# A change to a kernel

A Trainium2 kernel in Tile. Each change is traced through the code before it is run; then its result is given, and at the end why.

## The inputs

From the reference program:

~~~python
kernel_name = 'mk_adj_resnorm_d1_adj_256_054488'
def setup_inputs(seed: int = 0):
    np.random.seed(seed)
    _w = jnp.asarray
    def _rec_inputs():
        import jax
        import jax.numpy as jnp
        _gk = jax.random.key(seed)
        x = -7.109e-05 + 0.9999 * jax.random.normal(jax.random.fold_in(_gk, 1), (8, 2048, 256), jnp.float32)
        _a = jax.random.bernoulli(jax.random.fold_in(_gk, 2), 0.00390625, (2048, 2048))
        _a = jnp.logical_or(_a, jnp.swapaxes(_a, -1, -2))
        _a = jnp.logical_or(_a, jnp.eye(2048, dtype=bool))
        adj = _a.astype(jnp.int32)
        return x, adj
    x, adj = _rec_inputs()
    def _L0_gnn_setup():
        import jax, jax.numpy as jnp
        import numpy as np
        EPS = 1e-05
        def _layernorm(x, g, b):
            mu = jnp.mean(x, axis=-1, keepdims=True)
            var = jnp.mean(jnp.square(x - mu), axis=-1, keepdims=True)
            return (x - mu) * jax.lax.rsqrt(var + EPS) * g + b
        key = jax.random.key(seed)
        ks = jax.random.split(key, 8)
        F, N, C, H = (4096, 64, 256, 8)
        x = jax.random.normal(ks[0], (F, N, C), dtype=jnp.float32)
        adj = jax.random.randint(ks[1], (N, N), 0, 2, dtype=jnp.int32)
        adj = jnp.maximum(adj, jnp.eye(N, dtype=jnp.int32))
        s = 1.0 / np.sqrt(C)
        w_qkv = jax.random.normal(ks[2], (C, 3 * C), dtype=jnp.float32) * s
        w1 = jax.random.normal(ks[3], (C, C), dtype=jnp.float32) * s
        b1 = jnp.zeros((C,), dtype=jnp.float32)
        w2 = jax.random.normal(ks[4], (C, C), dtype=jnp.float32) * s
        b2 = jnp.zeros((C,), dtype=jnp.float32)
        ln1_g = jnp.ones((C,), jnp.float32)
        ln1_b = jnp.zeros((C,), jnp.float32)
        ln2_g = jnp.ones((C,), jnp.float32)
        ln2_b = jnp.zeros((C,), jnp.float32)
        return {'x': x, 'adj': adj, 'w_qkv': w_qkv, 'ln1_g': ln1_g, 'ln1_b': ln1_b, 'ln2_g': ln2_g, 'ln2_b': ln2_b, 'w1': w1, 'b1': b1, 'w2': w2, 'b2': b2}
    _L0_gnn_all = _L0_gnn_setup()
    _L0_gnn_in = {k: v for k, v in _L0_gnn_all.items() if k in ('w_qkv', 'ln1_g', 'ln1_b', 'ln2_g', 'ln2_b', 'w1', 'b1', 'w2', 'b2', )}
    del _L0_gnn_all
    return {
        "x": x,
        "adj": adj,
        "L0_gnn_w_qkv": _L0_gnn_in["w_qkv"],
        "L0_gnn_ln1_g": _L0_gnn_in["ln1_g"],
        "L0_gnn_ln1_b": _L0_gnn_in["ln1_b"],
        "L0_gnn_ln2_g": _L0_gnn_in["ln2_g"],
        "L0_gnn_ln2_b": _L0_gnn_in["ln2_b"],
        "L0_gnn_w1": _L0_gnn_in["w1"],
        "L0_gnn_b1": _L0_gnn_in["b1"],
        "L0_gnn_w2": _L0_gnn_in["w2"],
        "L0_gnn_b2": _L0_gnn_in["b2"],
    }
~~~

## The kernel

This version passes the check below.

~~~python
import math
from collections import deque
from contextlib import ExitStack
import concourse.bass as bass
import concourse.tile as tile
from concourse import mybir
from concourse._compat import with_exitstack
from concourse.masks import make_identity
F32 = mybir.dt.float32
BF16 = mybir.dt.bfloat16
I32 = mybir.dt.int32
F8 = mybir.dt.float8e5
AF = mybir.ActivationFunctionType
ALU = mybir.AluOpType
AX = mybir.AxisListType
P = 128
H = 8
D = 32
CH = 512
EPS = 1e-5
SUM_MIN = 1e-25
SUM_MAX = 1e19
BANK, TURNED = -1, -2
MASKED = -57344.0
BIG = 2.0 ** 64
LOWEST = -3.0e38
def stats(nc, small, t, mhalf):
    st = small.tile([P, nc.vector.BN_STATS_DIM], F32, name="st")
    nc.vector.bn_stats(st, t)
    mv = small.tile([P, nc.vector.BN_AGGR_DIM], F32, name="mv")
    nc.vector.bn_aggr(mv, st)
    rs = small.tile([P, 1], F32, name="rs")
    nc.gpsimd.tensor_scalar(rs, mv[:, 1:2], EPS, 1.0, op0=ALU.add, op1=ALU.mult)
    nc.gpsimd.tensor_tensor(rs, rs, mhalf, ALU.pow)
    return mv, rs
def normalize(nc, dst, t, mv, rs):
    nc.vector.tensor_scalar(dst, t, mv[:, 0:1], rs, op0=ALU.subtract, op1=ALU.mult)
@with_exitstack
def fast_path(ctx, tc, cst, x, adj, out, RS):
    nc = tc.nc
    F, N, C = x.shape
    NCK, TPC, MB = N // CH, CH // P, N // P
    dp = ctx.enter_context(tc.tile_pool(name="dp", bufs=1, space=bass.MemoryType.DRAM))
    mkp = ctx.enter_context(tc.tile_pool(name="mkp", bufs=2))
    ld = ctx.enter_context(tc.tile_pool(name="ld", bufs=3))
    kp = ctx.enter_context(tc.tile_pool(name="kp", bufs=2 * NCK + 2))
    qp = ctx.enter_context(tc.tile_pool(name="qp", bufs=NCK + 1))
    vp = ctx.enter_context(tc.tile_pool(name="vp", bufs=2 * NCK + 2))
    pp = ctx.enter_context(tc.tile_pool(name="pp", bufs=10))
    work = ctx.enter_context(tc.tile_pool(name="work", bufs=1))
    yp = ctx.enter_context(tc.tile_pool(name="yp", bufs=2))
    op = ctx.enter_context(tc.tile_pool(name="op", bufs=1))
    small = ctx.enter_context(tc.tile_pool(name="small", bufs=4))
    ps_s = [ctx.enter_context(tc.tile_pool(name=f"ps_s{i}", bufs=1, space=bass.MemoryType.PSUM)) for i in range(3)]
    ps_x = [ctx.enter_context(tc.tile_pool(name=f"ps_x{i}", bufs=1, space=bass.MemoryType.PSUM)) for i in range(2)]
    ctx.enter_context(tc.manual_schedule())
    ident, identb, wqkv, w1s, w2s = cst["ident"], cst["identb"], cst["wqkv"], cst["w1s"], cst["w2s"]
    state = {"pair": 0, "side": None, "turn": 0, "turned": False}
    def score_pair():
        i = state["pair"]
        state["pair"] = (i + 1) % 3
        return ps_s[i].tile([P, 2, CH], F32, name=f"s{i}")
    def bank(dt=F32):
        shape = [P, CH] if dt == F32 else [P, 2, CH]
        if state["side"] is not None:
            i = 1 - state["side"]
            return ps_x[i].tile(shape, dt, name=f"x{i}")
        i = state["turn"]
        state["turn"] = (i + 1) % 5
        pool = ps_s[i] if i < 3 else ps_x[i - 3]
        return pool.tile(shape, dt, name=f"s{i}" if i < 3 else f"x{i - 3}")
    MD = dp.tile([NCK, P, MB, CH], F8, name="md")
    MK = {}
    def turn_mask(qc, mc):
        if mc == 0:
            MK[0, qc] = mkp.tile([P, MB, CH], F8, name="mask")
        cv = ld.tile([P, TPC, CH], BF16, name="in")
        for half in range(2):
            t = ld.tile([P, 2, CH], I32, name="in")
            q0 = qc * CH + half * 2 * P
            nc.sync.dma_start(t, adj[q0:q0 + 2 * P, mc * CH:(mc + 1) * CH].rearrange("(j p) m -> p j m", p=P))
            nc.vector.tensor_scalar(cv[:, 2 * half:2 * half + 2, :], t, 0.0, MASKED, op0=ALU.is_le, op1=ALU.mult)
            yield 1
        yield 1
        for half in range(2):
            yield BANK
            ps = bank(BF16)
            for r in range(2):
                for j in range(TPC):
                    rr = 2 * half + r
                    nc.tensor.transpose(ps[:, r, j * P:(j + 1) * P], cv[:, j, rr * P:(rr + 1) * P], identb)
            nc.scalar.copy(MK[0, qc][:, mc * TPC + 2 * half:mc * TPC + 2 * half + 2, :], ps, saturate=False)
        if mc == NCK - 1:
            nc.sync.dma_start(MD[qc], MK[0, qc])
    def load_mask(f, qc):
        MK[f, qc] = mkp.tile([P, MB, CH], F8, name="mask")
        nc.sync.dma_start(MK[f, qc], MD[qc])
    QT, KT, V = {}, {}, {}
    def project(f, c):
        xc = ld.tile([P, TPC, C], F32, name="in")
        nc.sync.dma_start(xc, x[f, c * CH:(c + 1) * CH, :].rearrange("(j p) c -> p j c", p=P))
        yield 3
        yield TURNED
        state["turned"] = True
        xT = work.tile([P, 2, CH], F32, name="turned")
        for a in range(2):
            yield BANK
            ps = bank()
            for j in range(TPC):
                nc.tensor.transpose(ps[:, j * P:(j + 1) * P], xc[:, j, a * P:(a + 1) * P], ident)
            nc.scalar.copy(xT[:, a, :], ps)
        yield 1
        for store, pool, name, k0 in ((KT, kp, "kT", C), (QT, qp, "qT", 0)):
            if store is QT:
                QT[f, c] = pool.tile([P, 2, CH], F32, name=name)
            for g in range(2):
                if store is KT:
                    KT[f, c, g] = pool.tile([P, CH], F32, name=name)
                yield BANK
                ps = bank()
                for a in range(2):
                    nc.tensor.matmul(ps, wqkv[:, a, k0 + g * P:k0 + (g + 1) * P], xT[:, a, :],
                                     start=(a == 0), stop=(a == 1))
                nc.scalar.copy(KT[f, c, g] if store is KT else QT[f, c][:, g, :], ps)
        for g in range(2):
            yield BANK
            v = vp.tile([P, TPC, P], F32, name="v")
            ps = bank()
            for j in range(TPC):
                for a in range(2):
                    nc.tensor.matmul(ps[:, j * P:(j + 1) * P], xT[:, a, j * P:(j + 1) * P],
                                     wqkv[:, a, 2 * C + g * P:2 * C + (g + 1) * P], start=(a == 0), stop=(a == 1))
            nc.scalar.copy(v, ps.rearrange("p (j c) -> p j c", c=P))
            V[f, c, g] = v
        state["turned"] = False
    PT, O, OT, RC = {}, {}, {}, {}
    def scores(item):
        f, qc, g, mb = item
        pt = PT[item] = pp.tile([P, 4, CH], F32, name="p")
        ps2 = [score_pair() for _ in range(2)]
        for half in (1, 0):
            for j in range(2):
                r = D * (2 * half + j)
                nc.tensor.matmul(ps2[half][:, j, :], KT[f, mb // TPC, g][r:r + D, (mb % TPC) * P:(mb % TPC + 1) * P],
                                 QT[f, qc][r:r + D, g, :], start=True, stop=True)
        for half, ps in enumerate(ps2):
            nc.vector.tensor_tensor(pt[:, 2 * half:2 * half + 2, :], ps,
                                    MK[f, qc][:, mb, None, :].to_broadcast([P, 2, CH]), ALU.add)
        nc.scalar.activation(pt, pt, AF.Exp, scale=1.0 / math.sqrt(D))
    LAST = MB - 1
    def values(item):
        f, qc, g, mb = item
        grp = (f, qc, g)
        if mb == 0:
            i = state["side"]
            O[grp] = ps_x[i].tile([P, CH], F32, name=f"x{i}")
        for h in range(4):
            r = D * h
            nc.tensor.matmul(O[grp][r:r + D, :], V[f, mb // TPC, g][:, mb % TPC, r:r + D], PT[item][:, h, :],
                             start=(mb == 0), stop=(mb == LAST))
        if mb == LAST:
            OT[grp] = op.tile([P, CH], F32, name=f"oT{g}")
            nc.scalar.copy(OT[grp], O.pop(grp))
    POOLED = (0, 3, 5, 8, 10, 12, 14)
    MOVED = ((1, 4, 7, 11), (2, 6, 9, 13))
    SUM = 4
    def add_up(item):
        f, qc, g, mb = item
        for chain in MOVED:
            if mb in chain[1:]:
                nc.gpsimd.dma_start(PT[f, qc, g, chain[0]], PT.pop(item), accum_op=ALU.add)
        if mb in POOLED[1:]:
            first = PT[f, qc, g, POOLED[0]]
            nc.gpsimd.tensor_tensor(first, first, PT.pop(item), ALU.add)
    def norm(t):
        mv = small.tile([P, TPC, nc.vector.BN_AGGR_DIM], F32, name="mv")
        for j in range(TPC):
            st = small.tile([P, nc.vector.BN_STATS_DIM], F32, name="st")
            nc.vector.bn_stats(st, t[:, j, :])
            nc.vector.bn_aggr(mv[:, j, :], st)
            if j % 2:
                yield 1
        rs = small.tile([P, TPC], F32, name="rs")
        nc.gpsimd.tensor_scalar(rs, mv[:, :, 1], EPS, 1.0, op0=ALU.add, op1=ALU.mult)
        nc.gpsimd.tensor_tensor(rs, rs, cst["mhalf"], ALU.pow)
        nb = small.tile([P, TPC], F32, name="nb")
        nc.gpsimd.tensor_tensor(nb, mv[:, :, 0], rs, ALU.mult)
        nc.gpsimd.tensor_scalar(nb, nb, -1.0, 1.0, op0=ALU.mult, op1=ALU.mult)
        yield 2
        for j in range(TPC):
            nc.scalar.activation(t[:, j, :], t[:, j, :], AF.Identity, bias=nb[:, j:j + 1], scale=rs[:, j:j + 1])
        yield 1
    def rows(v):
        return v[:, None, :].to_broadcast([P, TPC, C])
    def denominator(f, qc, g):
        grp = (f, qc, g)
        terms = [PT.pop((f, qc, g, LAST))] + [PT.pop((f, qc, g, chain[0])) for chain in MOVED + (POOLED,)]
        yield BANK
        ps = bank()
        for n, term in enumerate(terms):
            for h in range(4):
                r = D * h
                nc.tensor.matmul(ps[r:r + D, :], cst["ones"], term[:, h, :], start=(n == 0), stop=(n == 3))
        dT = op.tile([P, CH], F32, name="dT")
        nc.scalar.copy(dT, ps)
        yield 1
        yield BANK
        ps = bank()
        for j in range(TPC):
            nc.tensor.transpose(ps[:, j * P:(j + 1) * P], dT[:, j * P:(j + 1) * P], ident)
        if g == 0:
            RC[f, qc] = op.tile([P, TPC, H], F32, name="rc")
        rc = RC[f, qc]
        den = ps.rearrange("p (j c) -> p j c", c=P)[:, :, ::D]
        nc.vector.reciprocal(rc[:, :, 4 * g:4 * g + 4], den)
        nc.vector.tensor_tensor(RS[:, 0], RS[:, 0], den, ALU.add)
        nc.vector.tensor_tensor(RS[:, 1], RS[:, 1], den, ALU.min)
        if g == 1:
            start(items.index((f, qc, g, LAST)) + SUM + 2, tail(f, qc), urgent=True)
    def tail(f, qc):
        rc = RC.pop((f, qc))
        xin = x[f, qc * CH:(qc + 1) * CH, :].rearrange("(j p) c -> p j c", p=P)
        y = yp.tile([P, TPC, C], F32, name="y")
        for gg in range(2):
            oT = OT.pop((f, qc, gg))
            yield BANK
            ps = bank()
            for j in range(TPC):
                nc.tensor.transpose(ps[:, j * P:(j + 1) * P], oT[:, j * P:(j + 1) * P], ident)
            nc.vector.tensor_tensor(y[:, :, gg * P:(gg + 1) * P].rearrange("p j (h d) -> p j h d", d=D),
                                    ps.rearrange("p (j h d) -> p j h d", h=4, d=D),
                                    rc[:, :, 4 * gg:4 * gg + 4, None].to_broadcast([P, TPC, 4, D]), ALU.mult)
        yield 1
        nc.gpsimd.dma_start(y, xin, accum_op=ALU.add)
        yield 5
        yield from norm(y)
        yield TURNED
        state["turned"] = True
        yT = work.tile([P, 2, CH], F32, name="turned")
        for a in range(2):
            yield BANK
            ps = bank()
            for j in range(TPC):
                nc.tensor.transpose(ps[:, j * P:(j + 1) * P], y[:, j, a * P:(a + 1) * P], ident)
            nc.scalar.activation(yT[:, a, :], ps, AF.Identity, bias=cst["be1c"][:, a:a + 1], scale=cst["g1c"][:, a:a + 1])
        yield 1
        nc.gpsimd.tensor_tensor(y, y, rows(cst["g1r"]), ALU.mult)
        nc.gpsimd.tensor_tensor(y, y, rows(cst["be1b2r"]), ALU.add)
        hT = work.tile([P, 2, CH], F32, name="hT")
        for d in range(2):
            yield BANK
            ps = bank()
            for a in range(2):
                nc.tensor.matmul(ps, w1s[:, a, d * P:(d + 1) * P], yT[:, a, :], start=(a == 0), stop=(a == 1))
            nc.scalar.activation(hT[:, d, :], ps, AF.Relu, bias=cst["b1s"][:, d:d + 1], scale=1.0)
        state["turned"] = False
        yield 1
        z = y
        for jj in range(0, TPC, 2):
            yield BANK
            ps = bank()
            for j in range(jj, jj + 2):
                for d in range(2):
                    nc.tensor.matmul(ps[:, (j - jj) * C:(j - jj + 1) * C], hT[:, d, j * P:(j + 1) * P], w2s[:, d, :],
                                     start=(d == 0), stop=(d == 1))
            nc.vector.tensor_tensor(z[:, jj:jj + 2, :], ps.rearrange("p (b c) -> p b c", c=C), z[:, jj:jj + 2, :], ALU.add)
        yield 1
        yield from norm(z)
        nc.gpsimd.tensor_tensor(z, z, rows(cst["g2r"]), ALU.mult)
        nc.gpsimd.tensor_tensor(z, z, rows(cst["be2r"]), ALU.add)
        nc.gpsimd.dma_start(z, xin, accum_op=ALU.add)
        yield 7
        yield from norm(z)
        nc.sync.dma_start(out[f, qc * CH:(qc + 1) * CH, :].rearrange("(j p) c -> p j c", p=P), z)
    fill = []
    def start(t, gen, urgent=False):
        fill.insert(0 if urgent else len(fill), [t, gen, 1])
    def advance(t, banks):
        for e in list(fill):
            while e[0] <= t:
                if e[2] == BANK:
                    if not banks:
                        break
                    banks -= 1
                elif e[2] == TURNED and state["turned"]:
                    break
                e[2] = next(e[1], None)
                if e[2] is None:
                    fill.remove(e)
                    break
                if e[2] > 0:
                    e[0] = t + e[2]
    def mask_ahead(qc):
        for mc in range(NCK):
            yield from turn_mask(qc, mc)
    items = [(f, qc, g, mb) for f in range(F) for qc in range(NCK) for g in range(2) for mb in range(MB)]
    LEAD = 2
    AHEAD = [(NCK - 2, 0, MB // 2), (NCK - 1, 0, MB // 2), (NCK - 1, 1, 0), (NCK - 1, 1, MB // 2)]
    for c in range(NCK):
        for _ in project(0, c):
            pass
        for _ in turn_mask(0, c):
            pass
    state["side"] = 0
    for k in range(LEAD):
        scores(items[k])
    for t, (f, qc, g, mb) in enumerate(items):
        if mb == 0 and t:
            state["side"] = 1 - state["side"]
        if f == 0 and g == 0 and mb == 0 and qc + 1 < NCK:
            start(t, mask_ahead(qc + 1))
        if g == 1 and mb == 0 and (f or qc == NCK - 1) and (f + 1 < F or qc + 1 < NCK):
            load_mask(f + (qc + 1) // NCK, (qc + 1) % NCK)
        if f + 1 < F and (qc, g, mb) in AHEAD:
            start(t, project(f + 1, AHEAD.index((qc, g, mb))))
        if mb:
            hurry = (g, qc) == (1, NCK - 1) or (f and g == qc == 0 and mb < MB // 2)
            advance(t, 2 if hurry and mb % 2 else 1)
        if t + LEAD < len(items):
            nf, _, ng, nmb = items[t + LEAD]
            t0 = t
            while (nf, nmb // TPC, 1) not in V:
                advance(t0, 1)
                t0 += 1
            scores(items[t + LEAD])
        values(items[t])
        add_up(items[t])
        if mb == LAST:
            start(t + SUM, denominator(f, qc, g), urgent=True)
    t = len(items)
    while fill:
        t += 1
        advance(t, 1)
@with_exitstack
def general_path(ctx, tc, cst, x, adj, out):
    nc = tc.nc
    F, N, C = x.shape
    NT, NCK, TPC = N // P, N // CH, CH // P
    keep = ctx.enter_context(tc.tile_pool(name="gkeep", bufs=1))
    wk = ctx.enter_context(tc.tile_pool(name="gwork", bufs=1))
    small = ctx.enter_context(tc.tile_pool(name="gsmall", bufs=2))
    psp = ctx.enter_context(tc.tile_pool(name="gps", bufs=2, space=bass.MemoryType.PSUM))
    ident = cst["ident"]
    wqkv, w1s, w2s = cst["wqkv"], cst["w1s"], cst["w2s"]
    qsel = keep.tile([P, 2], F32, name="qsel")
    for i in range(4):
        for par in range(2):
            nc.gpsimd.memset(qsel[i * D:(i + 1) * D, par:par + 1], 1.0 / math.sqrt(D) / BIG if i % 2 == par else 0.0)
    KT = keep.tile([P, 2, N], F32, name="gk")
    QT = keep.tile([P, 2, N], F32, name="gq")
    V = keep.tile([P, NT, C], F32, name="gv")
    with tc.For_i(0, F, 1) as f:
        for c in range(NCK):
            xc = wk.tile([P, TPC, C], F32, name="gx")
            nc.sync.dma_start(xc, x[bass.ds(f, 1), c * CH:(c + 1) * CH, :].rearrange("o (j p) c -> p (o j) c", p=P))
            xT = wk.tile([P, 2, CH], F32, name="gxT")
            ps = psp.tile([P, 2, CH], F32, name="g")
            for a in range(2):
                for j in range(TPC):
                    nc.tensor.transpose(ps[:, a, j * P:(j + 1) * P], xc[:, j, a * P:(a + 1) * P], ident)
            nc.scalar.copy(xT, ps)
            for dst, k0 in ((KT, C), (QT, 0)):
                ps = psp.tile([P, 2, CH], F32, name="g")
                for g in range(2):
                    for a in range(2):
                        nc.tensor.matmul(ps[:, g, :], wqkv[:, a, k0 + g * P:k0 + (g + 1) * P], xT[:, a, :],
                                         start=(a == 0), stop=(a == 1))
                nc.scalar.copy(dst[:, :, c * CH:(c + 1) * CH], ps)
            ps = psp.tile([P, 2, CH], F32, name="g")
            psv = ps.rearrange("p a (b c) -> p (a b) c", c=C)
            for j in range(TPC):
                for a in range(2):
                    nc.tensor.matmul(psv[:, j, :], xT[:, a, j * P:(j + 1) * P], wqkv[:, a, 2 * C:],
                                     start=(a == 0), stop=(a == 1))
            nc.scalar.copy(V[:, c * TPC:(c + 1) * TPC, :], psv)
        with tc.For_i(0, N, P) as n0:
            xs = wk.tile([P, C], F32, name="gxs")
            nc.sync.dma_start(xs, x[bass.ds(f, 1), bass.ds(n0, P), :].rearrange("o p c -> p (o c)"))
            ai = wk.tile([P, N], I32, name="gai")
            nc.sync.dma_start(ai, adj[bass.ds(n0, P), :])
            adjs = wk.tile([P, N], F32, name="gadj")
            nc.vector.tensor_scalar(adjs, ai, 0.0, -1.0, op0=ALU.is_le, op1=ALU.mult)
            q = wk.tile([P, 2, P], F32, name="gqn")
            nc.vector.tensor_copy(q, QT[:, :, bass.ds(n0, P)])
            qz = wk.tile([P, 2, 2, P], F32, name="gqz")
            for par in range(2):
                nc.vector.tensor_scalar(qz[:, :, par, :], q, qsel[:, par:par + 1], None, op0=ALU.mult)
            y = wk.tile([P, C], F32, name="gy")
            for h in range(H):
                g, i = divmod(h, 4)
                j, par = divmod(i, 2)
                sm = wk.tile([P, N], F32, name="gsm")
                mx = small.tile([P, NCK], F32, name="gmx")
                for mc in range(NCK):
                    ps = psp.tile([P, CH], F32, name="g")
                    nc.tensor.matmul(ps, qz[64 * j:64 * j + 64, g, par, :],
                                     KT[64 * j:64 * j + 64, g, mc * CH:(mc + 1) * CH], start=True, stop=True)
                    nc.vector.tensor_tensor_reduce(
                        out=sm[:, mc * CH:(mc + 1) * CH], in0=ps, in1=adjs[:, mc * CH:(mc + 1) * CH], scale=BIG,
                        scalar=LOWEST, op0=ALU.add, op1=ALU.max, accum_out=mx[:, mc:mc + 1])
                nb = small.tile([P, 1], F32, name="gnb")
                nc.vector.tensor_reduce(nb, mx, AX.X, ALU.max, negate=True)
                sums = small.tile([P, 1], F32, name="gsum")
                nc.scalar.activation(sm, sm, AF.Exp, bias=nb, scale=1.0, accum_out=sums)
                rsum = small.tile([P, 1], F32, name="grs")
                nc.vector.reciprocal(rsum, sums)
                o = psp.tile([P, D], F32, name="go")
                for mc in range(NCK):
                    pt = psp.tile([P, TPC, P], F32, name="g")
                    for r in range(TPC):
                        nc.tensor.transpose(pt[:, r, :], sm[:, mc * CH + r * P:mc * CH + (r + 1) * P], ident)
                    pts = wk.tile([P, TPC, P], F32, name="gpt")
                    nc.scalar.copy(pts, pt)
                    for r in range(TPC):
                        m = mc * TPC + r
                        nc.tensor.matmul(o, pts[:, r, :], V[:, m, h * D:(h + 1) * D], start=(m == 0), stop=(m == NT - 1))
                nc.vector.tensor_scalar(y[:, h * D:(h + 1) * D], o, rsum, None, op0=ALU.mult)
            nc.vector.tensor_tensor(y, y, xs, ALU.add)
            mv, rs = stats(nc, small, y, cst["mhalf"][:, 0:1])
            normalize(nc, y, y, mv, rs)
            nc.vector.tensor_tensor(y, y, cst["g1r"], ALU.mult)
            nc.vector.tensor_tensor(y, y, cst["be1r"], ALU.add)
            py = psp.tile([P, 2, P], F32, name="g")
            for a in range(2):
                nc.tensor.transpose(py[:, a, :], y[:, a * P:(a + 1) * P], ident)
            yT = wk.tile([P, 2, P], F32, name="gyT")
            nc.scalar.copy(yT, py)
            ph = psp.tile([P, 2, P], F32, name="g")
            for d in range(2):
                for a in range(2):
                    nc.tensor.matmul(ph[:, d, :], w1s[:, a, d * P:(d + 1) * P], yT[:, a, :], start=(a == 0), stop=(a == 1))
            hT = wk.tile([P, 2, P], F32, name="ghT")
            for d in range(2):
                nc.scalar.activation(hT[:, d, :], ph[:, d, :], AF.Relu, bias=cst["b1s"][:, d:d + 1], scale=1.0)
            pf = psp.tile([P, C], F32, name="g")
            for d in range(2):
                nc.tensor.matmul(pf, hT[:, d, :], w2s[:, d, :], start=(d == 0), stop=(d == 1))
            z = wk.tile([P, C], F32, name="gz")
            nc.vector.tensor_tensor(z, pf, y, ALU.add)
            nc.vector.tensor_tensor(z, z, cst["b2r"], ALU.add)
            mv, rs = stats(nc, small, z, cst["mhalf"][:, 0:1])
            normalize(nc, z, z, mv, rs)
            nc.vector.tensor_tensor(z, z, cst["g2r"], ALU.mult)
            nc.vector.tensor_tensor(z, z, cst["be2r"], ALU.add)
            nc.vector.tensor_tensor(z, z, xs, ALU.add)
            mv, rs = stats(nc, small, z, cst["mhalf"][:, 0:1])
            normalize(nc, z, z, mv, rs)
            nc.sync.dma_start(out[bass.ds(f, 1), bass.ds(n0, P), :].rearrange("o p c -> p (o c)"), z)
@with_exitstack
def kernel_body(
    ctx: ExitStack,
    tc: tile.TileContext,
    x: bass.AP,
    adj: bass.AP,
    w_qkv: bass.AP,
    ln1_g: bass.AP,
    ln1_b: bass.AP,
    ln2_g: bass.AP,
    ln2_b: bass.AP,
    w1: bass.AP,
    b1: bass.AP,
    w2: bass.AP,
    b2: bass.AP,
    out: bass.AP,
):
    nc = tc.nc
    F, N, C = x.shape
    assert C == H * D == 2 * P and N % CH == 0
    NCK, TPC = N // CH, CH // P
    const = ctx.enter_context(tc.tile_pool(name="const", bufs=1))
    cst = {}
    def weight(name, src):
        t = cst[name] = const.tile([P, 2, src.shape[1]], F32, name=name)
        nc.scalar.dma_start(t, src.rearrange("(a p) k -> p a k", p=P))
    def row_of(pool, name, v):
        t = cst[name] = pool.tile([P, C], F32, name=name)
        nc.scalar.dma_start(t, bass.AP(tensor=v.tensor, offset=v.offset, ap=[[0, P], [1, C]]))
    def cols_of(name, v):
        t = cst[name] = const.tile([P, 2], F32, name=name)
        nc.scalar.dma_start(t, v.rearrange("(a p) -> p a", p=P))
    weight("wqkv", w_qkv)
    weight("w1s", w1)
    weight("w2s", w2)
    cols_of("b1s", b1)
    cols_of("g1c", ln1_g)
    cols_of("be1c", ln1_b)
    for name, v in (("g1r", ln1_g), ("g2r", ln2_g), ("be2r", ln2_b), ("be1b2r", ln1_b)):
        row_of(const, name, v)
    with tc.tile_pool(name="tmp", bufs=1) as tmp:
        row_of(tmp, "b2r", b2)
        nc.gpsimd.tensor_tensor(cst["be1b2r"], cst["be1b2r"], cst.pop("b2r"), ALU.add)
    cst["ident"] = const.tile([P, P], F32, name="ident")
    make_identity(nc, cst["ident"])
    cst["identb"] = const.tile([P, P], BF16, name="identb")
    nc.vector.tensor_copy(cst["identb"], cst["ident"])
    cst["ones"] = const.tile([P, D], F32, name="ones")
    nc.gpsimd.memset(cst["ones"], 1.0)
    cst["mhalf"] = const.tile([P, TPC], F32, name="mhalf")
    nc.gpsimd.memset(cst["mhalf"], -0.5)
    RS = const.tile([P, 2, TPC, H // 2], F32, name="RS")
    nc.gpsimd.memset(RS[:, 0], 0.0)
    nc.gpsimd.memset(RS[:, 1], 1.0)
    fast_path(tc, cst, x, adj, out, RS)
    with tc.tile_pool(name="gd", bufs=1) as gd, \
            tc.tile_pool(name="gdp", bufs=1, space=bass.MemoryType.PSUM) as gdp:
        ok = gd.tile([P, 2], F32, name="ok")
        nc.vector.tensor_reduce(ok[:, 0:1], RS[:, 0].rearrange("p a b -> p (a b)"), AX.X, ALU.add)
        nc.vector.tensor_reduce(ok[:, 1:2], RS[:, 1].rearrange("p a b -> p (a b)"), AX.X, ALU.min)
        nc.vector.tensor_scalar(ok[:, 0:1], ok[:, 0:1], SUM_MAX, None, op0=ALU.is_le)
        nc.vector.tensor_scalar(ok[:, 1:2], ok[:, 1:2], SUM_MIN, None, op0=ALU.is_ge)
        ps = gdp.tile([2, 1], F32, name="okp")
        nc.tensor.matmul(ps, ok, cst["ones"][:, 0:1], start=True, stop=True)
        n_ok = gd.tile([2, 1], F32, name="nok")
        nc.vector.tensor_copy(n_ok, ps)
        ps1 = gdp.tile([1, 1], F32, name="okq")
        nc.tensor.matmul(ps1, n_ok, cst["ones"][0:2, 0:1], start=True, stop=True)
        bad = gd.tile([1, 1], I32, name="bad")
        nc.vector.tensor_scalar(bad, ps1, 2.0 * P, None, op0=ALU.is_lt)
        flag = nc.values_load(bad[0:1, 0:1], min_val=0, max_val=1)
    with tc.If(flag > 0):
        with tc.tile_pool(name="grow", bufs=1) as grow:
            row_of(grow, "be1r", ln1_b)
            row_of(grow, "b2r", b2)
            general_path(tc, cst, x, adj, out)
_PRE = "L0_gnn_"
_INS = ["x", "adj"] + [_PRE + n for n in ("w_qkv", "ln1_g", "ln1_b", "ln2_g", "ln2_b", "w1", "b1", "w2", "b2")]
_OUTS = [((8, 2048, 256), "float32")]
def kernel(**inputs):
    import numpy as _np
    import concourse.bacc as _bacc
    import concourse.tile as _tile
    from concourse import mybir as _mybir
    from concourse.bass_utils import run_bass_kernel_spmd as _run
    nc = _bacc.Bacc("TRN2", target_bir_lowering=False, num_devices=1)
    arrays, args = {}, []
    for name in _INS:
        a = _np.ascontiguousarray(inputs[name])
        arrays[f"in_{name}_dram"] = a
        args.append(nc.dram_tensor(f"in_{name}_dram", a.shape, _mybir.dt.from_np(a.dtype), kind="ExternalInput").ap())
    for i, (shape, dtype) in enumerate(_OUTS):
        dt = _mybir.dt.from_np(_np.dtype(dtype))
        args.append(nc.dram_tensor(f"out_{i}_dram", shape, dt, kind="ExternalOutput").ap())
    with _tile.TileContext(nc) as tc:
        kernel_body(tc, *args)
    r = _run(nc, [arrays], core_ids=[0])
    return r.results[0]["out_0_dram"]
~~~

## The check

Each version is built for the chip and then run in the instruction-level simulator with its race detector on. The run must end, and the outputs must be finite and agree with the reference within bounds. A version can fail by a data race, a semaphore race, a deadlock, NaN or inf, wrong values, a read of memory that it has not written, or a refusal by the build. The simulator fills memory that was never written with NaN and refuses most reads of bytes that still belong to an earlier tile. Tile gives a tile its slot at its first write; tiles of one tag take their slots in the order in which the code first writes them, while other ready work may be reordered; a deadlock over slots is found when the kernel is built.

## Change 1, to the kernel above

~~~diff
--- before.py
+++ after.py
@@ -161,8 +161,9 @@
         if mb == LAST:
             OT[grp] = op.tile([P, CH], F32, name=f"oT{g}")
             nc.scalar.copy(OT[grp], O.pop(grp))
-    POOLED = (0, 3, 5, 8, 10, 12, 14)
-    MOVED = ((1, 4, 7, 11), (2, 6, 9, 13))
+    POOLED = (0, 3, 6, 8, 11, 13, 15)
+    MOVED = ((1, 4, 7, 10), (2, 5, 9, 12))
+    ALONE = 14
     SUM = 4
     def add_up(item):
         f, qc, g, mb = item
@@ -178,8 +179,7 @@
             st = small.tile([P, nc.vector.BN_STATS_DIM], F32, name="st")
             nc.vector.bn_stats(st, t[:, j, :])
             nc.vector.bn_aggr(mv[:, j, :], st)
-            if j % 2:
-                yield 1
+            yield 1
         rs = small.tile([P, TPC], F32, name="rs")
         nc.gpsimd.tensor_scalar(rs, mv[:, :, 1], EPS, 1.0, op0=ALU.add, op1=ALU.mult)
         nc.gpsimd.tensor_tensor(rs, rs, cst["mhalf"], ALU.pow)
@@ -189,12 +189,12 @@
         yield 2
         for j in range(TPC):
             nc.scalar.activation(t[:, j, :], t[:, j, :], AF.Identity, bias=nb[:, j:j + 1], scale=rs[:, j:j + 1])
-        yield 1
+            yield 1
     def rows(v):
         return v[:, None, :].to_broadcast([P, TPC, C])
     def denominator(f, qc, g):
         grp = (f, qc, g)
-        terms = [PT.pop((f, qc, g, LAST))] + [PT.pop((f, qc, g, chain[0])) for chain in MOVED + (POOLED,)]
+        terms = [PT.pop((f, qc, g, ALONE))] + [PT.pop((f, qc, g, chain[0])) for chain in MOVED + (POOLED,)]
         yield BANK
         ps = bank()
         for n, term in enumerate(terms):
@@ -207,7 +207,7 @@
         yield BANK
         ps = bank()
         for j in range(TPC):
-            nc.tensor.transpose(ps[:, j * P:(j + 1) * P], dT[:, j * P:(j + 1) * P], ident)
+            nc.tensor.transpose(ps[:, j * P:(j + 1) * P], dT[:, j::TPC], ident)
         if g == 0:
             RC[f, qc] = op.tile([P, TPC, H], F32, name="rc")
         rc = RC[f, qc]
@@ -216,17 +216,17 @@
         nc.vector.tensor_tensor(RS[:, 0], RS[:, 0], den, ALU.add)
         nc.vector.tensor_tensor(RS[:, 1], RS[:, 1], den, ALU.min)
         if g == 1:
-            start(items.index((f, qc, g, LAST)) + SUM + 2, tail(f, qc), urgent=True)
+            start(items.index((f, qc, g, LAST)) + SUM + 2, tail(f, qc), 1)
     def tail(f, qc):
         rc = RC.pop((f, qc))
-        xin = x[f, qc * CH:(qc + 1) * CH, :].rearrange("(j p) c -> p j c", p=P)
+        xin = x[f, qc * CH:(qc + 1) * CH, :].rearrange("(p j) c -> p j c", p=P)
         y = yp.tile([P, TPC, C], F32, name="y")
         for gg in range(2):
             oT = OT.pop((f, qc, gg))
             yield BANK
             ps = bank()
             for j in range(TPC):
-                nc.tensor.transpose(ps[:, j * P:(j + 1) * P], oT[:, j * P:(j + 1) * P], ident)
+                nc.tensor.transpose(ps[:, j * P:(j + 1) * P], oT[:, j::TPC], ident)
             nc.vector.tensor_tensor(y[:, :, gg * P:(gg + 1) * P].rearrange("p j (h d) -> p j h d", d=D),
                                     ps.rearrange("p (j h d) -> p j h d", h=4, d=D),
                                     rc[:, :, 4 * gg:4 * gg + 4, None].to_broadcast([P, TPC, 4, D]), ALU.mult)
@@ -245,6 +245,7 @@
             nc.scalar.activation(yT[:, a, :], ps, AF.Identity, bias=cst["be1c"][:, a:a + 1], scale=cst["g1c"][:, a:a + 1])
         yield 1
         nc.gpsimd.tensor_tensor(y, y, rows(cst["g1r"]), ALU.mult)
+        yield 1
         nc.gpsimd.tensor_tensor(y, y, rows(cst["be1b2r"]), ALU.add)
         hT = work.tile([P, 2, CH], F32, name="hT")
         for d in range(2):
@@ -267,14 +268,17 @@
         yield 1
         yield from norm(z)
         nc.gpsimd.tensor_tensor(z, z, rows(cst["g2r"]), ALU.mult)
+        yield 1
         nc.gpsimd.tensor_tensor(z, z, rows(cst["be2r"]), ALU.add)
+        yield 1
         nc.gpsimd.dma_start(z, xin, accum_op=ALU.add)
         yield 7
         yield from norm(z)
-        nc.sync.dma_start(out[f, qc * CH:(qc + 1) * CH, :].rearrange("(j p) c -> p j c", p=P), z)
+        nc.sync.dma_start(out[f, qc * CH:(qc + 1) * CH, :].rearrange("(p j) c -> p j c", p=P), z)
     fill = []
-    def start(t, gen, urgent=False):
-        fill.insert(0 if urgent else len(fill), [t, gen, 1])
+    def start(t, gen, rank=2):
+        fill.append([t, gen, 1, rank])
+        fill.sort(key=lambda e: e[3])
     def advance(t, banks):
         for e in list(fill):
             while e[0] <= t:
@@ -326,7 +330,7 @@
         values(items[t])
         add_up(items[t])
         if mb == LAST:
-            start(t + SUM, denominator(f, qc, g), urgent=True)
+            start(t + SUM, denominator(f, qc, g), 0)
     t = len(items)
     while fill:
         t += 1
~~~

### Trace

1. The hunks, in order.
- `POOLED`, `MOVED`, new `ALONE = 14`: which `p` tiles (pool `pp`, `bufs=10`) are summed where, and how long each lives.
- `norm`: a yield after every `j` in both loops; trace order only.
- `denominator`: the lone term becomes block 14; `dT[:, j::TPC]` is transposed; `tail` starts at rank 1.
- `tail`: `xin` and `out` become `(p j)`, `oT[:, j::TPC]`, three more yields; touches tags `y` (2 slots), `turned`, `hT`, `rc`, `oT0`, `oT1`, `mv`, `nb` and PSUM `x0`/`x1`.
- `start`: stable sort by rank; `denominator` at rank 0.

2. Is every block summed once? `MB = 16`. `POOLED` holds 0,3,6,8,11,13,15, `MOVED` holds 1,4,7,10 and 2,5,9,12, and `ALONE` is 14: all of 0..15, once each. Four terms match `stop=(n == 3)`. Block 15 is added to `first` by `add_up(items[t])`, traced before `start(t + SUM, denominator...)`. Block 14 is in no chain, so it is still in `PT` for the pop.

3. Do ten `p` slots suffice? The group's last item is T; `denominator` begins at T+4 in `advance`, ahead of `scores(items[t + LEAD])`. At T+3 the old group holds 0,1,2,14. The new group has 0..4 allocated (T+3 is mb=2, scoring block 4): 9. At T+4 (mb=3) the generator pops `terms`, yields `BANK`, `e[2] > 0` is false, and the `while` continues. With rank 0 it is first in `fill` and takes the step's bank, so its matmuls precede the scoring of block 5. Mid-group the live set is 0,1,2, the current block and two ahead: 6. The peak of 9 fits.

4. Do the token mappings agree? Column n of `dT` and `oT` is query `qc*CH + n`, since `project` keeps `(j p)` and transposes in order. `dT[:, j::TPC]` picks n = 4p+j, shape [128,128], so `rc[p, j]` and `y[p, j]` are token 4p+j. `(p j)` with p=128 gives row 4p+j for `xin` and `out`. `yT` column `j*P+p` comes from `y[:, j, ...]`, and `hT[:, d, j*P:(j+1)*P]` returns it to `z[p, j]`. `RS` is reduced over everything. The mapping is consistent.

5. Is the strided operand legal? It is an fp32 SBUF read by TensorE; dim 0 is the partition and the step of 4 elements stays inside the 512-element row. The Trainium skill, "SBUF — State Buffer", states that later dims are element steps along the partition, limited by a 16-bit field; 4 fits, and the start j*4 bytes is element-aligned. The PSUM output stays contiguous.

6. Timeline of `tail`. T is (qc,1,15); step T+n is mb=n-1 of the next g=0 group up to n=16. `denominator`: banks at T+4, T+5, then `tail` is started for T+6.
- T+6, T+7: two transposes banks; T+8: accumulate DMA, `yield 5`.
- T+13..16: `bn_stats` j=0..3. T+17 is mb=0, where `if mb:` skips `advance`.
- T+18: `rs`, `nb`; T+20..23: activations.
- T+20, T+21: `denominator` of g=0 takes the banks; it writes `rc` and the earlier `oT0`, `rc` readers ended at T+7.
- T+24, 25: `yT`; T+26: `g1r`; T+27, 28: `hT`, `turned` false; T+29, 30: `z`.
- T+31, 32, 34, 35: stats; T+36: `rs`; T+38..41: activations; T+42..44: gpsimd ops and DMA; T+51..54 stats; T+55; T+57..60; T+61: store.

Competing generators of rank 2 cannot take a bank first.

7. Do two `y` slots suffice? Tails start 32 steps apart. The second writes `y` at T+38, the third at T+70. The first stores at T+61, so 9 steps of margin remain. Delay comes only from `TURNED`. The stores close the lifetime before the third write if that delay stays under 9.

8. How long can `project` hold `turned`? Tail periods relative to each T: wants it at T+24, holds to T+28. `project` needs 8 banks.
- `AHEAD[0]` (2,0,8): T=(1,1,15), start T+9, `TURNED` at T+12, banks T+12..16, 18, 19; T+20, 21 go to `denominator`; the last at T+22. A check of the `yield 1` after bank two: it resumes the next step with that step's bank, costing nothing. The release is at T+22, before T+24. At f=0 `mask_ahead` sits earlier in `fill` at rank 2 and takes 8 banks by about T+13, which may push `project` some steps later, and the tail waits; a few steps, inside the margin or close.
- f=0 in detail: `mask_ahead` starts at T+1 (first advance T+2); each `turn_mask` takes 3 yields then 2 banks. mc0: loads T+2, 3, yield T+4, banks blocked T+5..7, then T+8, 9. mc1: loads T+9, 10, banks T+12, 13 (T+11 yields). mc2: banks T+16, 18. mc3: banks T+22, 23. `project` gets T+14, 15, 19, then from T+24: five more, to T+28. The tail passes `TURNED` at T+29, five steps late, storing near T+66, before T+70.
- `AHEAD[2]` (3,1,0) starts at T+17, waits on `TURNED`, and interleaves likewise; hurry steps give two banks.

9. Does the `in` tag (3 slots) lock? `xc` lives from T+9 until its second transpose bank at T+15. mc1 allocates `cv` and two `t`: `xc` is traced at T+9 after `cv` and the first `t`; each `t` is freed by its own `tensor_scalar`. `cv` gets its slot at first write. Live set: `xc`, `cv`, one `t`: 3. At T+13 mc1's `cv` readers are traced before mc2's loads, so again `xc`, `t`, `cv`, and every release is traced ahead of its need.

10. Overlapping norms, `small` with 4 slots per tag. The first tail's second `norm` spans T+31..41; the second tail's first begins at T+45; the first's third spans T+51..60 beside the second's activations T+52..55. At most two `mv`, `rs`, `nb` are live. `st` dies within its step.

11. PSUM. Every `bank()` tile is written and read inside one resume; none of the new yields falls between a `bank()` and its reader. `hT` is allocated after the new yield and read by T+30, long before the next tail. Data order across yields is tracked by Tile per tile: `yT` activations read `ps`, and transposes reading `y` precede the `g1r` write.

12. The projection deadline. `while (nf, nmb // TPC, 1) not in V: advance(t0, 1)` forces `V`, and `KT`, `QT` of that chunk are made earlier in the same generator. At mb=0 `side` has already flipped, so a bank is never the open `O`. `kp`, `vp` (10 slots): late projection only lowers pressure. The closing `while fill` drains the remaining tails.

13. Weighing. Coverage, mapping and legality close. The riskiest places are slot counts: `pp` at 9 of 10, closed by `denominator` at rank 0, and `yp` with two slots, closed by the store near T+61..66 against the third write at T+70. A slot deadlock from a miscounted delay remains the possible fault; the forecast is a pass.

Verdict before the run: it passes the check (chance of passing: 77 in 100).

### Result

The version passed the check.

## Why change 1 passed

A near version deadlocked:

~~~text
DeadlockException: Deadlock detected!
Tile x1_3570 (needed by I-3571, InstMatmult from kernel.py::229) is waiting for a slot of tag 'x1' (without tag= or offset=, a tile's tag is its name) of pool 'ps_x1' (bufs=1); all of that tag's slots are held by x1_3564.
Tile y_3563 (needed by I-3569, InstTensorTensor from kernel.py::230) is waiting for a slot of tag 'y' (without tag= or offset=, a tile's tag is its name) of pool 'yp' (bufs=2); all of that tag's slots are held by y_1962, y_2751.
If the tiles on a line above must be live at the same time, raise bufs= for their tag or give some of them another tag.
  line 546, in kernel: with _tile.TileContext(nc) as tc:
~~~

From that version to this one:

~~~diff
--- before.py
+++ after.py
@@ -217,5 +217,5 @@
         nc.vector.tensor_tensor(RS[:, 1], RS[:, 1], den, ALU.min)
         if g == 1:
-            start(items.index((f, qc, g, LAST)) + SUM + 2, tail(f, qc), urgent=True)
+            start(items.index((f, qc, g, LAST)) + SUM + 2, tail(f, qc), 1)
     def tail(f, qc):
         rc = RC.pop((f, qc))
@@ -277,6 +277,7 @@
         nc.sync.dma_start(out[f, qc * CH:(qc + 1) * CH, :].rearrange("(p j) c -> p j c", p=P), z)
     fill = []
-    def start(t, gen, urgent=False):
-        fill.insert(0 if urgent else len(fill), [t, gen, 1])
+    def start(t, gen, rank=2):
+        fill.append([t, gen, 1, rank])
+        fill.sort(key=lambda e: e[3])
     def advance(t, banks):
         for e in list(fill):
@@ -330,5 +331,5 @@
         add_up(items[t])
         if mb == LAST:
-            start(t + SUM, denominator(f, qc, g), urgent=True)
+            start(t + SUM, denominator(f, qc, g), 0)
     t = len(items)
     while fill:
~~~

The tightest place is `yp` (`bufs=2`). It is enough that a tail's store is traced before the tail two later first writes `y`. The message states the slot rule; the order comes from the code. The step counts below are by hand, not run.

Take T as item (0,1,1,15). `project` holds `turned` until T+28. The tail's first `z` bank falls at T+35, and `denominator` takes T+36 and T+37. At T+38 the old tail and the next tail both want the one bank.

The stable `fill.sort(key=lambda e: e[3])`, with every tail at rank 1, serves the older first. Its store lands at T+70, the step in which the third tail begins, and it is again served first. The margin is zero steps.

With `fill.insert(0 ...)` the newer tail took T+38 and T+39, so the old store slid to T+72. The third tail's `tensor_tensor` (I-3569) then waited for a slot held by `y_1962` and `y_2751`, likely tails (0,1) and (0,2). It also kept `x1_3564` from I-3571. The old tail's last activation likely queued behind an `Exp` that needs the blocked VectorE.

Before the change, the shorter tails stored earlier, which protected the urgent insert. The build deadlock gave no program. The simulator pass settles nothing about the chip.

The trace in hindsight. The outcome was reached partly by a wrong cause. Steps 7 and 8 found the right place, `yp`, but closed it on a margin that does not exist.
- Step 7: "Delay comes only from `TURNED`" is false. `denominator` takes the banks at T+36 and T+37, and skipped mb=0 steps add delay.
- Step 8: "storing near T+66" is false. The store is at T+70, nine steps after T+61.
- Step 13: "the store near T+61..66" is false; the latest counted is T+70. What closes it is the older-first order among tails, which the trace never tested.
- Step 8: that `AHEAD[2]` "waits on `TURNED`" is false. The projection before it has released `turned` two steps earlier, so it passes at once, and the tail waits on it.
- Step 11: `hT` "read by T+30" is false for the delayed tail, whose last read is at T+38. The next `hT` is written much later, so nothing follows from it.

Step 8's "by about T+13" was corrected in place to T+23. The result settles the slot-deadlock doubt and shows that the build accepts the strided transposes.

To carry over. When added yields lengthen a generator that holds a tile from a pool with few slots, follow its most delayed instance to its last reader, counting every lost bank and skipped step. Then check which of two overlapping instances the list serves first.
